# A change to a kernel

A Trainium2 kernel in raw Bass. Each change is traced through the code before it is run; then its result is given, and at the end why.

## The inputs

From the reference program:

~~~python
kernel_name = 'mk_early_fusion_embed_d2_tok_img1024_r4_9e9d65'
~~~

The reference program's inputs, by name, type and shape:

~~~text
x: float32 [32, 3, 128, 128]
x_txt: int32 [32, 128]
L0_tok_W: float32 [768, 256]
L0_tok_b: float32 [256]
L0_txt_weight: float32 [50257, 256]
L0_attn_wq: float32 [256, 256]
L0_attn_wk: float32 [256, 256]
L0_attn_wv: float32 [256, 256]
L0_ffn_w_up: float32 [1024, 256]
L0_ffn_w_down: float32 [256, 1024]
L1_attn_omega: float32 [1, 1, 512]
L1_attn_Win: float32 [1024, 256]
L1_attn_Wl: float32 [512, 512]
L1_attn_bl: float32 [512]
L1_attn_Wv: float32 [512, 512]
L1_attn_bv: float32 [512]
L1_attn_Wout: float32 [256, 512]
L1_ffn_router_indices: int32 [512, 2]
L1_ffn_routing_weights: float32 [512, 8]
L1_ffn_gate_up_proj: float32 [8, 256, 512]
L1_ffn_gate_up_proj_bias: float32 [8, 512]
L1_ffn_down_proj: float32 [8, 256, 256]
L1_ffn_down_proj_bias: float32 [8, 256]
~~~

## The kernel

This version passes the check below. Parts that the changes do not touch are left out, as marked.

~~~python
from contextlib import ExitStack
import concourse.bass as bass
from concourse import mybir
ALU = mybir.AluOpType
ACT = mybir.ActivationFunctionType
F32 = mybir.dt.float32
F32R = mybir.dt.float32r
I32 = mybir.dt.int32
U32 = mybir.dt.uint32
AX_X = mybir.AxisListType.X
P = 128
NB = 32
D = 256
DC = D // P
N_IMG = 64
N_TXT = 128
T = N_IMG + N_TXT
KP = 3 * 16 * 16
KPC = KP // P
FF = 1024
FC = FF // P
G = NB // 2
TILES = 3
GT = TILES * P
DI = 512
IC = DI // P
C_DECAY = 8.0
# ... lines 28 to 31 left out
MT = 512
LIMIT = 7.0
ALPHA = 1.702
def wait(eng, sem, count):
    if isinstance(count, int) and count <= 0:
        return
    eng.wait_ge(sem, count)
# ... lines 39 to 43 left out
def part_a(nc, W, io, consts):
    with ExitStack() as ctx:
        def sb(name, shape, dt=F32):
            return ctx.enter_context(nc.sbuf_tensor(name, shape, dt))
        def sem(name):
            return ctx.enter_context(nc.semaphore(name))
        stage = sb("weight_stage", [P, 4 * DI])
# ... lines 51 to 59 left out
        mask = sb("causal_mask", [P, TILES, D])
        patches = sb("patches", [P, KPC, P])
        pat_h, pat_l = sb("patches_hi", [P, KPC, P], F32R), sb("patches_lo", [P, KPC, P], F32R)
        emb = sb("embedded", [P, 2, TILES, D])
        stats, moments = sb("ln_stats", [P, TILES, 6]), sb("ln_moments", [P, TILES, 2])
        ve, rstd = sb("ln_var_eps", [P, TILES]), sb("ln_rstd", [P, TILES])
        xn = sb("x_normed", [P, TILES, D])
        xT_h, xT_l = sb("xT_hi", [P, DC, GT], F32R), sb("xT_lo", [P, DC, GT], F32R)
        tT_h, tT_l = sb("tT_hi", [P, DC, GT], F32R), sb("tT_lo", [P, DC, GT], F32R)
        v_h, v_l = sb("v_hi", [P, TILES, D], F32R), sb("v_lo", [P, TILES, D], F32R)
        prob = sb("probs", [P, TILES, D])
# ... lines 71 to 76 left out
        den2, scale2 = sb("ln2_den", [P, TILES]), sb("ln2_scale", [P, TILES])
# ... lines 78 to 81 left out
        warm = sb("exp_table_warm", [P, 1])
        sqsum = sb("gelu_sq_sum", [P, GT])
        act_h, act_l = sb("gelu_hi", [P, FC, GT], F32R), sb("gelu_lo", [P, FC, GT], F32R)
# ... lines 85 to 90 stand in the diff
        XT = ps[:, 0:2, :]
        SC = ps[:, 2:4, :].rearrange("p a b -> p (a b)")
        VO = ps[:, 4:6, :].rearrange("p a b -> p (a b)")
        ident, ones, halfpow = consts.ident, consts.ones, consts.halfpow
        s = {}
        for name in """tern_in stage_in0 stage_in1 ids_in0 ids_in1 w_hi w_lo w_abs_parts w_abs w_alpha w_alpha_ps w_sum w_sign const_in mask_zero mask_ready
                merge_ps qk_in qk_ready
                patch_in patch_hi patch_lo tok_done emb_img text_in0 text_in1 ln_stats ln_aggr ln_ve ln_rstd ln_out xT_done
# ... lines 99 to 105 stand in the diff
        chunks = []
        for src, hi, lo in ((io["tokW"], tok_h, tok_l), (io["wvT"], wv_h, wv_l), (io["WinT"], W.in_h, W.in_l),
                            (io["WoutT"], W.out_h, W.out_l)):
            cols = flat(hi).shape[1]
            for a in range(0, cols, 1024):
                b = min(cols, a + 1024)
                chunks.append((src[:, a:b], flat(hi)[:, a:b], flat(lo)[:, a:b], b - a))
# ... lines 113 to 121 stand in the diff
                  "patch_split": 3, "gather": 3}
        def run(eng, piece, prepare=None):
            def step(g, sl, half):
                if prepare is not None and isinstance(g, int):
                    prepare(g)
                for kind, k in order:
                    off = offset.get(kind, 1)
# ... lines 129 to 154 left out
        ids_in = [s["ids_in0"], s["ids_in1"]]
        stage_half = [stage[:, 0:1024], stage[:, 1024:2048]]
# ... lines 157 to 162 stand in the diff
                        sp.wait_ge(s["w_lo"], n - 1)
                    if n in (3, 4):
                        sp.wait_ge(s["w_sum"], 4)
                    sp.dma_start(stage_half[n % 2][:, 0:cols], src).then_inc(stage_in[n % 2], 16)
                if g == -3:
                    sp.dma_start(wq, io["wq"]).then_inc(s["qk_in"], 16)
                    sp.dma_start(wk, io["wk"]).then_inc(s["qk_in"], 16)
                    sp.dma_start(bias_tok[:], io["tokb"]).then_inc(s["const_in"], 16)
                for n in tern_of.get(g, ()):
                    sp.wait_ge(s["w_lo"], 3)
                    wait(sp, s["w_sum"], 2 * n)
                    sp.dma_start(stage[:], tern[n][0]).then_inc(s["tern_in"], 16)
            def piece(kind, k, n, sl, half):
                if kind == "patch_load":
                    wait(sp, s["patch_lo"], n)
                    wait(sp, s["patch_hi"], n)
                    sp.dma_start(patches[:], io["patches"][n]).then_inc(s["patch_in"], 16)
                if kind == "ids_load":
                    wait(sp, text_in[sl], 32 * half)
                    sp.dma_start(ids[:, sl, :], io["ids"][n]).then_inc(ids_in[sl], 16)
                if kind == "h2" and k == TILES - 1:
                    sp.wait_ge(s["h2_done"], TILES * (n + 1))
                    for j in range(2):
                        sp.dma_start(io["h2"][2 * n + j, 0:N_IMG, :],
# ... lines 187 to 192 stand in the diff
            nc.gpsimd.memset(mask[:], 0.0).then_inc(s["mask_zero"], 1)
            pool.wait_ge(s["mask_zero"], 1)
            nc.gpsimd.affine_select(out=mask[:, 0, :], in_=mask[:, 0, :], compare_op=ALU.is_ge, fill=MASKED,
# ... lines 196 to 205 left out
            def piece(kind, k, n, sl, half):
# ... lines 207 to 230 left out
                if kind == "rscale":
                    pool.wait_ge(s["ms_done"], n + 1)
                    wait(pool, s["rden_done"], n)
                    nc.gpsimd.tensor_tensor(rms[:], ms[:], halfpow[:, 0, 0:TILES], ALU.pow).then_inc(s["rms_done"], 1)
                if kind == "root2":
# ... lines 236 to 238 left out
                    nc.gpsimd.tensor_scalar(pair[:, 1, :], moments2[:, :, 1], LN_EPS, None,
                                            ALU.add).then_inc(s["ln2_pair"], 1)
                    pool.wait_ge(s["ln2_pair"], n + 1)
                    nc.gpsimd.tensor_tensor(roots[:], pair[:], halfpow[:, 0:1, 0:TILES].to_broadcast([P, 2, TILES]),
                                            ALU.pow).then_inc(s["ln2_roots"], 1)
            run(pool, piece)
# ... lines 245 to 250 stand in the diff
                    nc.scalar.activation(hi_, stage_half[n % 2][:, 0:cols], ACT.Copy).then_inc(s["w_hi"], 1)
                if g == -3:
                    sc.wait_ge(s["merge_ps"], 1)
                    nc.scalar.activation(qk_h[:], SC[:, 0:DC * D].rearrange("p (a b) -> p a b", a=DC), ACT.Copy,
                                         scale=float(D) ** -0.5).then_inc(s["qk_ready"], 1)
            def hi(out, in_, done, got, freed, n):
                sc.wait_ge(got, n + 1)
                wait(sc, freed, n)
                nc.scalar.activation(out, in_, ACT.Copy).then_inc(done, 1)
# ... lines 260 to 269 left out
            def piece(kind, k, n, sl, half):
                if kind == "gelu":
# ... lines 272 to 275 left out
                    nc.scalar.activation(act[:, k % DEEP, :], ps[:, 6 + k % 2, 0:GT], ACT.Gelu).then_inc(s["gelu_done"], 1)
                    if k:
# ... lines 278 to 283 stand in the diff
                if kind == "exp":
                    sc.wait_ge(s["negmax_done"], n + 1)
                    wait(sc, s["rinv_done"], n)
                    for i in range(TILES):
                        last = nc.scalar.activation(prob[:, i, :], prob[:, i, :], ACT.Exp, bias=negmax[:, i:i + 1],
# ... lines 289 to 306 left out
        def _(v):
            def ternary(n):
# ... lines 309 to 313 left out
                nc.vector.tensor_reduce(absum[:, n:n + 1], abparts[:], AX_X, ALU.add).then_inc(s["w_abs"], 1)
                v.wait_ge(s["w_alpha_ps"], n + 1)
                nc.vector.tensor_scalar(half_alpha[:, n:n + 1], ps[:, 7, n:n + 1], 0.5 / (D * FF), None,
                                        ALU.mult).then_inc(s["w_alpha"], 1)
                v.wait_ge(s["w_alpha"], n + 1)
                for part in range(2):
# ... lines 320 to 322 left out
                    nc.vector.tensor_scalar(tern_tmp, stage[:, col], -1.0, half_alpha[:, n:n + 1], ALU.mult,
                                            ALU.is_gt).then_inc(s["w_sign"], 1)
                    v.wait_ge(s["w_sign"], k + 1)
                    last = nc.vector.scalar_tensor_tensor(out=out[:, col], in0=stage[:, col],
# ... lines 327 to 333 stand in the diff
                    nc.vector.tensor_tensor(lo_, stage_half[n % 2][:, 0:cols], hi_.bitcast(F32),
                                            ALU.subtract).then_inc(s["w_lo"], 1)
                if g == -3:
                    v.wait_ge(s["qk_ready"], 1)
                    nc.vector.scalar_tensor_tensor(out=qk_l[:], in0=SC[:, 0:DC * D].rearrange("p (a b) -> p a b", a=DC),
                                                   scalar=float(D) ** -0.5, in1=qk_h[:].bitcast(F32), op0=ALU.mult,
                                                   op1=ALU.subtract).then_inc(s["qk_ready"], 1)
                    v.wait_ge(s["const_in"], 16)
                    v.wait_ge(s["mask_ready"], 1)
            def lo(out, in_, hi_, got, done, n):
                v.wait_ge(got, n + 1)
                nc.vector.tensor_tensor(out, in_, hi_, ALU.subtract).then_inc(done, 1)
            def piece(kind, k, n, sl, half):
# ... lines 347 to 370 left out
                if kind == "pT_split":
                    lo(pT_l[:], ps[:, 0:2, :].rearrange("p a b -> p (a b)")[:, 0:5 * P]
                       .rearrange("p (a b) -> p a b", a=5), pT_h[:].bitcast(F32), s["pT_hi"], s["pT_lo"], n)
                    nc.vector.reciprocal(rinv[:], rowsum[:]).then_inc(s["rinv_done"], 1)
                if kind == "patch_split":
                    v.wait_ge(s["patch_in"], 16 * (n + 1))
                    wait(v, s["tok_done"], n)
# ... lines 378 to 383 stand in the diff
                    settle(v)
                    for i in range(TILES):
                        last = nc.vector.tensor_tensor_reduce(prob[:, i, :], SC[:, i * D:(i + 1) * D], mask[:, i, :],
                                                              1.0, MASKED, ALU.add, ALU.max, rowmax[:, i:i + 1])
                    last.then_inc(s["max_done"], 1)
                    v.wait_ge(s["max_done"], n + 1)
                    nc.vector.tensor_scalar(negmax[:], rowmax[:], -1.0, None, ALU.mult).then_inc(s["negmax_done"], 1)
                if kind == "emb":
                    v.wait_ge(s["tok_done"], n + 1)
                    wait(v, s["h1_done"], n - 1)
                    nc.vector.tensor_tensor(emb[:, sl, 0, :], ps[:, 2, 0:D], bias_tok[:], ALU.add).then_inc(s["emb_img"], 1)
# ... lines 395 to 435 left out
                    nc.vector.tensor_scalar(rden[:], rms[:], RMS_EPS, None, ALU.add).then_inc(s["rden_done"], 1)
# ... lines 437 to 459 left out
        def _(pe):
            def prepare(g):
                if g == -3:
# ... lines 463 to 467 left out
                    last.then_inc(s["merge_ps"], 1)
# ... lines 469 to 474 left out
            def turn(x, done):
                for i in range(TILES):
                    for c in range(DC):
                        last = nc.tensor.transpose(XT[:, c, i * P:(i + 1) * P], x[:, i, c * P:(c + 1) * P], ident[:])
                last.then_inc(done, 1)
            def keys(x, k, i):
                if i < 2:
# ... lines 482 to 487 stand in the diff
                                     stop=True).then_inc(s["w_alpha_ps"], 1)
                if kind == "up":
                    if k < 2:
                        wait(pe, s["h2_done"], TILES * n - 1 + k)
# ... lines 492 to 587 left out
def part_b(nc, W, io, consts):
    TT = T // 4
    R_RES, R_RING = 12, 4
    SQRT_HALF = 0.5 ** 0.5
    with ExitStack() as ctx:
# ... lines 593 to 606 stand in the diff
        stats, moments = sb("B_stats", [P, 6]), sb("B_moments", [P, 2])
        ve, nmean = sb("B_var_eps", [P, 1]), sb("B_minus_mean", [P, 1])
        rstd, shift = sb("B_rstd", [P, 2]), sb("B_shift", [P, 2])
        xn = sb("B_normed", [P, 2, D])
        x_h, x_l = sb("B_x_hi", [P, 2, DC, P], F32R), sb("B_x_lo", [P, 2, DC, P], F32R)
        u2 = sb("B_log_decay", [P, DI])
# ... lines 613 to 615 left out
        stage = sb("B_stage", [P, 2, 4, DI])
# ... lines 617 to 622 left out
        ps = ctx.enter_context(nc.psum_tensor("psB", [P, 8, 512], F32))
        U, LAM, DRIVE, GATE = range(4)
        TURN, OUT, STATE, DOT = 3, 4, 5, 7
        def bank(what, j):
            return (4 * j + "l v xi z".split().index(what)) % 3
        def state(j, k):
            return ps[:, STATE + j % 2, k * P:(k + 1) * P]
        def previous(j, k):
            return state(j, k - 1) if k else state(j - 1, 3)
# ... lines 632 to 639 stand in the diff
        res_in = [ctx.enter_context(nc.semaphore("B_res_in%d" % q)) for q in range(8)]
        arrived = [ctx.enter_context(nc.semaphore("B_arrived%d" % q)) for q in range(4)]
        stored = [ctx.enter_context(nc.semaphore("B_stored%d" % q)) for q in range(4)]
# ... lines 643 to 647 left out
        def wait_stored(eng, j):
            if j >= 0:
                eng.wait_ge(stored[j % 4], 16 * (j // 4 + 1))
# ... lines 651 to 659 left out
            return 0 <= j < TT
        FIRST, LAST = -5, TT + 3
# ... lines 662 to 675 stand in the diff
                    j = i - 2
                    wait_stored(sp, j - 4)
                    sp.wait_ge(s["res"], j + 1)
                    sp.dma_start(io["out"][:, 4 * j:4 * j + 4, :], res[:, j % R_RES, :]).then_inc(stored[j % 4], 16)
                if has(i + 9):
                    load(i + 9)
                if has(i + 2):
# ... lines 683 to 687 left out
                    for g in range(IC):
                        sp.dma_start(ring[g * NB:(g + 1) * NB, j % R_RING].rearrange("b r w c -> b (r w c)"),
                                     stage[:, j % 2, :, g * P:(g + 1) * P]).then_inc(arrived[j % 4], 16)
# ... lines 691 to 693 left out
        def _(pool):
# ... lines 695 to 699 left out
            for i in range(FIRST, LAST):
# ... lines 701 to 712 left out
                if has(i + 1):
# ... lines 714 to 716 left out
                    nc.gpsimd.tensor_tensor(lu[:, j % 2], ring[:, j % R_RING, :, LAM, :], ring[:, j % R_RING, :, U, :],
                                            ALU.mult).then_inc(s["lu"], 1)
                if has(i + 5):
# ... lines 720 to 722 left out
                    nc.gpsimd.tensor_scalar(nmean[:], moments[:, 0:1], -1.0, None, ALU.mult).then_inc(s["ve"], 1)
# ... lines 724 to 727 left out
                    pool.wait_ge(s["rstd"], j + 1)
                    nc.gpsimd.tensor_tensor(shift[:, j % 2:j % 2 + 1], nmean[:], rstd[:, j % 2:j % 2 + 1],
# ... lines 730 to 755 stand in the diff
                    j = i + 2
                    sc.wait_ge(s["z"], j + 1)
                    wait(sc, s["gate"], j)
                    nc.scalar.activation(th_z[:], ps[:, bank("z", j), :], ACT.Tanh, scale=0.5).then_inc(s["tanh_z"], 1)
# ... lines 760 to 766 stand in the diff
                    wait(sc, s["y"], j - 1)
                    nc.scalar.activation(hs[:, j % 2].rearrange("p a b -> p (a b)"), ps[:, STATE + j % 2, :],
                                         ACT.Copy).then_inc(s["hs"], 1)
                if has(i + 3):
                    j = i + 3
                    sc.wait_ge(s["l"], j + 1)
                    nc.scalar.activation(ps[:, bank("l", j), :], ps[:, bank("l", j), :], ACT.Tanh,
                                         scale=0.5).then_inc(s["tanh_l"], 1)
                if has(i + 4):
                    j = i + 4
                    wait(sc, s["xT"], j - 1)
                    sc.wait_ge(s["shift"], j + 1)
                    nc.scalar.activation(xn[:, j % 2, :], res[:, j % R_RES, :], ACT.Identity,
                                         scale=rstd[:, j % 2:j % 2 + 1],
# ... lines 781 to 787 left out
                if has(i - 1):
# ... lines 789 to 791 left out
                    nc.scalar.activation(y_h[:, j % 2].rearrange("p a b -> p (a b)"), ps[:, TURN, :],
                                         ACT.Copy).then_inc(s["y_hi"], 1)
                if has(i + 4):
                    j = i + 4
                    wait(sc, s["z"], j - 1)
                    sc.wait_ge(s["xT"], j + 1)
                    nc.scalar.activation(x_h[:, j % 2], XT, ACT.Copy).then_inc(s["x_hi"], 1)
                if has(i + 3):
# ... lines 800 to 802 left out
                    nc.scalar.activation(stage[:, j % 2, U, :], ps[:, bank("v", j), :], ACT.Copy,
                                         scale=rs[:, j % 2:j % 2 + 1]).then_inc(s["u"], 1)
                    sc.wait_ge(s["log_decay"], j + 1)
                    nc.scalar.activation(stage[:, j % 2, LAM, :], u2[:], ACT.Exp).then_inc(s["lam"], 1)
                    if has(j + 1):
# ... lines 808 to 850 stand in the diff
                j, k = t // 4, t % 4
                if k == 0:
# ... lines 853 to 855 left out
                nc.vector.tensor_tensor_reduce(prod[:], ring[:, j % R_RING, k, U, :], previous(j, k), 1.0, 0.0, ALU.mult,
                                               ALU.add, part[:, t % 2:t % 2 + 1]).then_inc(s["scan"], 1)
                nc.vector.tensor_tensor(state(j, k), ring[:, j % R_RING, k, LAM, :], previous(j, k),
                                        ALU.mult).then_inc(s["scan"], 1)
                v.wait_ge(s["scan"], decayed(t))
                nc.vector.tensor_tensor(state(j, k), state(j, k), ring[:, j % R_RING, k, DRIVE, :],
                                        ALU.subtract).then_inc(s["scan"], 1)
# ... lines 863 to 874 left out
            for i in range(FIRST, LAST):
# ... lines 876 to 878 left out
                if has(i - 2):
                    j = i - 2
                    v.wait_ge(s["wout"], j + 1)
                    nc.vector.scalar_tensor_tensor(out=res[:, j % R_RES, :], in0=ps[:, OUT, 0:D], scalar=0.5,
                                                   in1=res[:, j % R_RES, :], op0=ALU.mult,
                                                   op1=ALU.add).then_inc(s["res"], 1)
                if has(i + 2):
                    j = i + 2
                    v.wait_ge(s["tanh_z"], j + 1)
                    nc.vector.scalar_tensor_tensor(out=stage[:, j % 2, GATE, :], in0=th_z[:], scalar=1.0,
                                                   in1=ps[:, bank("z", j), :], op0=ALU.add,
                                                   op1=ALU.mult).then_inc(s["gate"], 1)
# ... lines 891 to 899 stand in the diff
                    wait(v, s["aggr"], j)
                    wait_res_in(v, j)
# ... lines 902 to 906 left out
                if has(i - 1):
                    j = i - 1
                    v.wait_ge(s["y_hi"], j + 1)
                    nc.vector.tensor_tensor(y_l[:, j % 2].rearrange("p a b -> p (a b)"), ps[:, TURN, :],
                                            y_h[:, j % 2].rearrange("p a b -> p (a b)").bitcast(F32),
                                            ALU.subtract).then_inc(s["y_lo"], 1)
                if has(i + 4):
                    j = i + 4
                    v.wait_ge(s["x_hi"], j + 1)
                    nc.vector.tensor_tensor(x_l[:, j % 2], XT, x_h[:, j % 2].bitcast(F32),
                                            ALU.subtract).then_inc(s["x_lo"], 1)
                step(i, 3)
                if has(i + 3):
                    j = i + 3
                    v.wait_ge(s["lam"], j + 1)
                    if j == 0:
                        nc.vector.tensor_scalar(stage[:, 0, LAM, :], stage[:, 0, LAM, :], first[:], None,
                                                ALU.mult).then_inc(s["first_ready"], 1)
                        v.wait_ge(s["first_ready"], 2)
                    v.wait_ge(s["xi"], j + 1)
                    nc.vector.scalar_tensor_tensor(out=stage[:, j % 2, DRIVE, :], in0=stage[:, j % 2, LAM, :], scalar=1.0,
                                                   in1=ps[:, bank("xi", j), :], op0=ALU.subtract,
# ... lines 929 to 953 stand in the diff
                                                 (x_l[:, j % 2, c, :], hi[:, c, :]))]
                for n, (a, b) in enumerate(terms):
                    last = nc.tensor.matmul(out, a, b, start=(not biased and ks[0] == 0 and n == 0),
                                            stop=(ks[-1] == DC - 1 and n == len(terms) - 1),
# ... lines 958 to 1015 left out
def part_c(nc, io, consts):
    MQ = MT // P
    SLOTS = 4
    with ExitStack() as ctx:
        def sb(name, shape, dt=F32):
            return ctx.enter_context(nc.sbuf_tensor(name, shape, dt))
        ident, halfpow = consts.ident, consts.halfpow
        acc, xn = sb("C_residual", [P, MQ, D]), sb("C_normed", [P, MQ, D])
# ... lines 1024 to 1032 left out
        raw = sb("C_raw", [P, 2, 6 * D])
        w_h, w_l = sb("C_w_hi", [P, SLOTS, 6 * D], F32R), sb("C_w_lo", [P, SLOTS, 6 * D], F32R)
        gate, up, th, glu = (sb("C_" + x, [P, 2, MT]) for x in ("gate", "up", "tanh", "glu"))
        a_h, a_l = sb("C_act_hi", [P, 2, 2, MT], F32R), sb("C_act_lo", [P, 2, 2, MT], F32R)
        ps = ctx.enter_context(nc.psum_tensor("psC", [P, 8, 512], F32))
# ... lines 1038 to 1046 left out
        raw_in = [s["raw_in0"], s["raw_in1"]]
        next_split = {0: 3, **{e: e + 2 for e in range(2, E_N - 2)}}
        rows = io["out"].rearrange("b t d -> (b t) d")[0:MT, :].rearrange("(q p) d -> p q d", p=P)
# ... lines 1050 to 1063 left out
        def _(pool):
            def split(e):
                pool.wait_ge(s["w_hi"], e + 1)
                nc.gpsimd.tensor_tensor(w_l[:, e % SLOTS, :], raw[:, e % 2, :], w_h[:, e % SLOTS, :].bitcast(F32),
                                        ALU.subtract).then_inc(s["w_lo"], 1)
# ... lines 1069 to 1081 left out
        def _(sc):
            def split(e):
                sc.wait_ge(raw_in[e % 2], 16 * (e // 2 + 1))
                if e >= SLOTS:
                    sc.wait_ge(s["down"], MQ * (e - SLOTS + 1))
                nc.scalar.activation(w_h[:, e % SLOTS, :], raw[:, e % 2, :], ACT.Copy).then_inc(s["w_hi"], 1)
# ... lines 1088 to 1180 left out
        def _(pe):
# ... lines 1182 to 1204 left out
            def down(e):
# ... lines 1206 to 1215 left out
            for e in range(E_N):
# ... lines 1217 to 1223 left out
                if e >= 2:
                    down(e - 2)
            down(E_N - 2)
            down(E_N - 1)
def program(nc, io):
    with ExitStack() as ctx:
# ... lines 1230 to 1241 stand in the diff
            @block.gpsimd
# ... lines 1243 to 1249 stand in the diff
                nc.gpsimd.affine_select(out=consts.ident[:], in_=consts.ident[:], compare_op=ALU.not_equal, fill=1.0,
                                        base=0, pattern=[[-1, P]], channel_multiplier=1).then_inc(made, 1)
                pool.wait_ge(made, 1)
        part_a(nc, W, io, consts)
        part_b(nc, W, io, consts)
        part_c(nc, io, consts)
def kernel(x, x_txt, L0_tok_W, L0_tok_b, L0_txt_weight, L0_attn_wq, L0_attn_wk, L0_attn_wv, L0_ffn_w_up,
# ... lines 1257 to 1262 left out
    def rows(a):
# ... lines 1264 to 1268 left out
    vectors = np.stack([np.asarray(a).reshape(IC, P).T for a in (L1_attn_omega, L1_attn_bl, L1_attn_bv)], axis=1)
# ... lines 1270 to 1289 left out
    io, ins = {}, {}
    for name, a in arrays.items():
        a = np.ascontiguousarray(np.asarray(a))
        ins[f"in_{name}"] = a
        io[name] = nc.dram_tensor(f"in_{name}", a.shape, mybir.dt.from_np(a.dtype), kind="ExternalInput").ap()
    io["wq"] = io["wq"].rearrange("p (k n) -> p k n", k=DC)
    io["wk"] = io["wk"].rearrange("p (k n) -> p k n", k=DC)
    io["h2"] = nc.dram_tensor("layer0_out", (NB, T, D), F32, kind="Internal").ap()
    io["out"] = nc.dram_tensor("out_dram", (NB, T, D), F32, kind="ExternalOutput").ap()
# ... lines 1299 to 1301 left out
~~~

## The check

Each version is built for the chip and then run in the instruction-level simulator with its race detector on. The run must end, and the outputs must be finite and agree with the reference within bounds. A version can fail by a data race, a semaphore race, a deadlock, NaN or inf, wrong values, a read of memory that it has not written, or a refusal by the build. The simulator fills memory that was never written with NaN and refuses most reads of bytes that still belong to an earlier tile.

## Change 1, to the kernel above

~~~diff
--- before.py
+++ after.py
@@ -85,6 +85,13 @@
         flat_act = act[:].rearrange("p a b -> p (a b)")
         wq, wk = (flat_act[:, i * DC * D:(i + 1) * DC * D].rearrange("p (a b) -> p a b", a=DC) for i in range(2))
         tern_tmp = sq[:].rearrange("p a b -> p (a b)")[:, 0:1024]
+        vec, soft = sb("channel_vectors", [P, 3, IC]), sb("softplus", [P, 7, IC])
+        raw_l = stage[:].rearrange("p (a b) -> p a b", a=IC)
+        flat = lambda t: t[:].rearrange("p a b -> p (a b)")
+        raw_in = [flat(patches)[:, 0:DI], flat(mask)[:, 0:DI]]
+        flat_emb = emb[:].rearrange("p a b c -> p (a b c)")
+        raw_v = [flat(xn)[:, 0:DI]] + [flat_emb[:, m * DI:(m + 1) * DI] for m in range(3)]
+        nat = [flat(prob)[:, m * D:(m + 1) * D] for m in range(3)] + [flat(xn)[:, DI:DI + D]]
         ms, rms = sb("rms_mean", [P, TILES]), sb("rms_root", [P, TILES])
         rden, rscale = sb("rms_den", [P, TILES]), sb("rms_scale", [P, TILES])
         ps = ctx.enter_context(nc.psum_tensor("psA", [P, 8, 512], F32))
@@ -99,7 +106,8 @@
                 x_hi x_lo t_done t_hi t_lo v_done v_hi v_lo score_done max_done negmax_done exp_done pT_done pT_hi
                 pT_lo pv_done rinv_done h1_done ln2_stats ln2_aggr ln2_pair ln2_roots ln2_den ln2_scale ln2_out
                 x2T_done x2_hi x2_lo up_done gelu_done sq_done ffn_hi ffn_lo ffn_lo_v sqsum_done ss_done ms_done rms_done
-                warmed rden_done rscale_done down_done h2_done stored""".split():
+                warmed rden_done rscale_done down_done h2_done stored
+                vec_in c1 c2 c3 c4 c5 c6 c7 c8 rows_out raw_l_in raw_in raw_v_in nat_ps nat_ready m_ps m_hi m_lo""".split():
             s[name] = sem("A_" + name)
         def flat(t):
             return t[:].rearrange("p a b -> p (a b)")
@@ -113,9 +121,10 @@
         tern = [(io["upT"], 0, flat(up_w)), (io["downT"], 1, flat(dn_w))]
         block = ctx.enter_context(nc.Block())
         order = """ids_load exp tok ternary.0 up.0 up.1 pT patch_split patch_load emb pT_split root1 gelu.0 v v_split
-                gelu.1 up.2 up.3 gelu.2 add.1 apply1 pv up.4 gelu.3 add.2 xT gelu.4 up.5 x_split ternary.1 gelu.5 up.6
-                add.3 up.7 gelu.6 gelu.7 exp_table t h1 root2 gather t_split add.4 add.5 down.0 down.1 score
-                scale2 add.6 add.7 x2T ss down.2 max x2_split rscale h2.0 h2.1 h2.2""".split()
+                merge.0 gelu.1 up.2 up.3 gelu.2 add.1 apply1 pv merged.0 up.4 gelu.3 add.2 merge.1 xT gelu.4 up.5 x_split ternary.1
+                gelu.5 merged.1 up.6 add.3 up.7 merge.2 gelu.6 gelu.7 merged.2 exp_table t h1 root2 gather t_split add.4 add.5
+                merge.3 down.0 down.1 merged.3 score scale2 add.6 add.7 x2T ss merge.4 down.2 max x2_split merged.4 rscale
+                h2.0 h2.1 h2.2""".split()
         order = [(w.split(".")[0], int((w + ".0").split(".")[1])) for w in order]
         offset = {"up": 0, "gelu": 0, "add": 0, "down": 0, "ss": 0, "rscale": 0, "h2": 0, "tok": 2, "emb": 2, "root1": 2, "apply1": 2,
                   "xT": 2, "x_split": 2, "t": 2, "t_split": 2, "score": 2, "max": 2, "ternary": 2, "patch_load": 4, "ids_load": 3,
@@ -157,6 +166,25 @@
         @block.sync
         def _(sp):
             def prepare(g):
+                if g == -4:
+                    sp.dma_start(vec[:], io["vectors"]).then_inc(s["vec_in"], 16)
+                if g == 1:
+                    sp.wait_ge(s["c8"], 1)
+                    sp.dma_start(W.rows[0].rearrange("(k m p) -> p k m", p=P, k=3), vec[:],
+                                 allow_slow_non_contiguous=True).then_inc(s["rows_out"], 16)
+                if g == G - 4:
+                    sp.wait_ge(s["w_lo"], len(chunks))
+                    sp.dma_start(stage[:], io["WlT"]).then_inc(s["raw_l_in"], 16)
+                if g == G - 2:
+                    sp.wait_ge(s["patch_lo"], G)
+                    sp.wait_ge(s["max_done"], G)
+                    sp.wait_ge(s["xT_done"], G)
+                    for c in range(DC):
+                        sp.dma_start(raw_in[c], io["WinT"][:, 2 * DI * c:2 * DI * c + DI]).then_inc(s["raw_in"], 16)
+                    sp.dma_start(raw_v[0], io["WvT"][:, 0:DI]).then_inc(s["raw_v_in"], 16)
+                if g == G - 1:
+                    sp.wait_ge(s["h1_done"], G)
+                    sp.dma_start(flat_emb, io["WvT"][:, DI:4 * DI]).then_inc(s["raw_v_in"], 16)
                 for n in chunks_of.get(g, ()):
                     src, _, _, cols = chunks[n]
                     if n >= 2:
@@ -187,6 +215,7 @@
                                      h[j * N_IMG:(j + 1) * N_IMG, sl, 0, :]).then_inc(s["stored"], 16)
                         sp.dma_start(io["h2"][2 * n + j, N_IMG:T, :], h[:, sl, 1 + j, :]).then_inc(s["stored"], 16)
             run(sp, piece, prepare)
+            sp.wait_ge(s["rows_out"], 16)
             sp.wait_ge(s["stored"], 64 * G)
         @block.gpsimd
         def _(pool):
@@ -245,6 +274,11 @@
         @block.scalar
         def _(sc):
             def prepare(g):
+                if g == -1:
+                    sc.wait_ge(s["c1"], 1)
+                    nc.scalar.activation(soft[:, 1, :], soft[:, 0, :], ACT.Exp, scale=-1.0).then_inc(s["c2"], 1)
+                    sc.wait_ge(s["c3"], 1)
+                    nc.scalar.activation(soft[:, 3, :], soft[:, 2, :], ACT.Ln).then_inc(s["c4"], 1)
                 for n in chunks_of.get(g, ()):
                     _, hi_, _, cols = chunks[n]
                     sc.wait_ge(stage_in[n % 2], 16 * (n // 2 + 1))
@@ -278,6 +312,16 @@
                         square(n, k - 1)
                     if k == FC - 1:
                         square(n, k)
+                if kind == "merged" and isinstance(n, int) and n == G - 1:
+                    if k == 0:
+                        sc.wait_ge(s["nat_ps"], 1)
+                        nc.scalar.activation(flat(prob)[:, 0:DI], ps[:, 2, :], ACT.Copy)
+                        nc.scalar.activation(nat[2], ps[:, 3, 0:D], ACT.Copy)
+                        nc.scalar.activation(nat[3], ps[:, 3, D:2 * D], ACT.Copy).then_inc(s["nat_ready"], 1)
+                    else:
+                        hi_ = (W.l_h, W.v_h)[(k - 1) // 2]
+                        sc.wait_ge(s["m_ps"], k)
+                        nc.scalar.activation(hi_[:, (k - 1) % 2, :], ps[:, 2 + (k - 1) % 2, :], ACT.Copy).then_inc(s["m_hi"], 1)
                 if kind == "exp_table":
                     wait(sc, s["warmed"], n)
                     nc.scalar.activation(warm[:], ones[:, 0:1], ACT.Exp).then_inc(s["warmed"], 1)
@@ -327,7 +371,34 @@
                                                           scalar=half_alpha[:, n:n + 1], in1=tern_tmp,
                                                           op0=ALU.is_gt, op1=ALU.subtract)
                     last.then_inc(s["w_sum"], 1)
+            def softplus():
+                omega = vec[:, 0, :]
+                v.wait_ge(s["vec_in"], 16)
+                nc.vector.scalar_tensor_tensor(out=soft[:, 0, :], in0=omega, scalar=-1.0, in1=omega, op0=ALU.mult,
+                                               op1=ALU.max).then_inc(s["c1"], 1)
+                v.wait_ge(s["c2"], 1)
+                nc.vector.tensor_scalar(soft[:, 2, :], soft[:, 1, :], 1.0, None, ALU.add).then_inc(s["c3"], 1)
+                v.wait_ge(s["c3"], 1)
+                v.wait_ge(s["c4"], 1)
+                nc.vector.tensor_scalar(soft[:, 4, :], soft[:, 2, :], -1.0, None, ALU.add).then_inc(s["c5"], 1)
+                v.wait_ge(s["c5"], 1)
+                nc.vector.tensor_scalar(soft[:, 5, :], soft[:, 4, :], 0.0, None, ALU.is_equal).then_inc(s["c5"], 1)
+                v.wait_ge(s["c5"], 2)
+                nc.vector.tensor_tensor(soft[:, 4, :], soft[:, 4, :], soft[:, 5, :], ALU.add).then_inc(s["c5"], 1)
+                nc.vector.tensor_tensor(soft[:, 3, :], soft[:, 3, :], soft[:, 5, :], ALU.add).then_inc(s["c5"], 1)
+                v.wait_ge(s["c5"], 4)
+                nc.vector.reciprocal(soft[:, 6, :], soft[:, 4, :]).then_inc(s["c6"], 1)
+                nc.vector.tensor_tensor(soft[:, 2, :], soft[:, 1, :], soft[:, 3, :], ALU.mult).then_inc(s["c6"], 1)
+                v.wait_ge(s["c6"], 2)
+                nc.vector.tensor_tensor(soft[:, 0, :], soft[:, 2, :], soft[:, 6, :], ALU.mult).then_inc(s["c7"], 1)
+                v.wait_ge(s["c7"], 1)
+                nc.vector.scalar_tensor_tensor(out=soft[:, 1, :], in0=omega, scalar=0.0, in1=soft[:, 0, :], op0=ALU.max,
+                                               op1=ALU.add).then_inc(s["c7"], 1)
+                v.wait_ge(s["c7"], 2)
+                nc.vector.tensor_scalar(vec[:, 0, :], soft[:, 1, :], -C_DECAY / 2, None, ALU.mult).then_inc(s["c8"], 1)
             def prepare(g):
+                if g == -1:
+                    softplus()
                 for n in chunks_of.get(g, ()):
                     _, hi_, lo_, cols = chunks[n]
                     v.wait_ge(s["w_hi"], n + 1)
@@ -378,6 +449,11 @@
                     nc.vector.tensor_copy(pat_h[:], patches[:]).then_inc(s["patch_hi"], 1)
                 if kind == "ternary" and isinstance(n, int) and n == 0:
                     ternary(k)
+                if kind == "merged" and isinstance(n, int) and n == G - 1 and k:
+                    hi_, lo_ = ((W.l_h, W.l_l), (W.v_h, W.v_l))[(k - 1) // 2]
+                    v.wait_ge(s["m_hi"], k)
+                    nc.vector.tensor_tensor(lo_[:, (k - 1) % 2, :], ps[:, 2 + (k - 1) % 2, :],
+                                            hi_[:, (k - 1) % 2, :].bitcast(F32), ALU.subtract).then_inc(s["m_lo"], 1)
                 if kind == "max":
                     v.wait_ge(s["score_done"], n + 1)
                     wait(v, s["pT_done"], n)
@@ -482,6 +558,26 @@
                     return x[:, k, 0:2 * P]
                 return x[:, k, :].rearrange("p (t c) -> p t c", t=TILES)[:, 0:3:2, :]
             def piece(kind, k, n, sl, half):
+                if kind == "merge" and isinstance(n, int) and n == G - 1:
+                    if k == 0:
+                        pe.wait_ge(s["raw_l_in"], 16)
+                        pe.wait_ge(s["raw_in"], 32)
+                        pe.wait_ge(s["max_done"], G)
+                        for m in range(IC):
+                            for c in range(DC):
+                                last = nc.tensor.transpose(ps[:, 2 + m // 2, (m % 2) * D + c * P:(m % 2) * D + (c + 1) * P],
+                                                           raw_in[c][:, m * P:(m + 1) * P], ident[:])
+                        last.then_inc(s["nat_ps"], 1)
+                    else:
+                        c = (k - 1) % 2
+                        pe.wait_ge(s["nat_ready"], 1)
+                        wait(pe, s["m_lo"], k - 2)
+                        if k == 3:
+                            pe.wait_ge(s["raw_v_in"], 32)
+                        for m in range(IC):
+                            last = nc.tensor.matmul(ps[:, 2 + c, :], nat[m][:, c * P:(c + 1) * P],
+                                                    raw_l[:, m, :] if k < 3 else raw_v[m], start=(m == 0), stop=(m == IC - 1))
+                        last.then_inc(s["m_ps"], 1)
                 if kind == "ternary" and isinstance(n, int) and n == 0:
                     pe.wait_ge(s["w_abs"], k + 1)
                     nc.tensor.matmul(ps[:, 7, k:k + 1], ones[:], absum[:, k:k + 1], start=True,
@@ -593,14 +689,9 @@
         def sb(name, shape, dt=F32):
             return ctx.enter_context(nc.sbuf_tensor(name, shape, dt))
         ident, ones, halfpow = consts.ident, consts.ones, consts.halfpow
-        vec = sb("B_channel_vectors", [P, 3, IC])
-        sp_ = sb("B_softplus", [P, 8, IC])
-        raw_in = sb("B_raw_Win", [P, DC, DI])
-        raw_l, raw_v = sb("B_raw_Wl", [P, IC, DI]), sb("B_raw_Wv", [P, IC, DI])
-        nat = sb("B_Win_rows", [P, IC, D])
-        diag = sb("B_diagonals", [P, 3, IC, P])
-        sp_row = sb("B_decay_row", [P, DI])
-        bias_row = sb("B_bias_rows", [P, 2, DI])
+        rows = sb("B_channel_rows", [P, 3, DI])
+        sp_row, l_row, v_row = (rows[:, k, :] for k in range(3))
+        warm = sb("B_table_warm", [P, 1])
         minus = sb("B_minus_same_batch", [P, P])
         first = sb("B_not_first_step", [P, 1])
         res = sb("B_residual", [P, R_RES, D])
@@ -632,8 +723,7 @@
         XT = ps[:, OUT, D:2 * D].rearrange("p (c t) -> p c t", c=DC)
         dot = ps[:, DOT, :]
         s = {}
-        for name in """vec_in raw_in c1 c2 c3 c4 c5 c6 c7 decay_vec nat_ps nat_ready merge_ps m_hi m_lo diag_ready row_ps
-                row_ready minus_zero minus_ready first_ready first_sum h_zero bias_l bias_v
+        for name in """rows_in swept minus_zero first_ready first_sum h_zero bias_l bias_v
                 stats aggr ve rstd shift applied xT x_hi x_lo l v xi z tanh_l log_decay lam vsq rs u drive
                 tanh_z gate lu scan dot hs y yT y_hi y_lo wout res""".split():
             s[name] = ctx.enter_context(nc.semaphore("B_" + name))
@@ -662,14 +752,14 @@
         block = ctx.enter_context(nc.Block())
         @block.sync
         def _(sp):
-            sp.dma_start(vec[:], io["vectors"]).then_inc(s["vec_in"], 16)
-            sp.dma_start(raw_in[:], io["WinT"].rearrange("p (c n) -> p c n", c=DC)[:, :, 0:DI]).then_inc(s["raw_in"], 16)
-            sp.dma_start(raw_l[:].rearrange("p a b -> p (a b)"), io["WlT"]).then_inc(s["raw_in"], 16)
-            sp.dma_start(raw_v[:].rearrange("p a b -> p (a b)"), io["WvT"]).then_inc(s["raw_in"], 16)
             def load(j):
                 wait_stored(sp, j - R_RES)
                 sp.dma_start(res[:, j % R_RES, :], io["h2"][:, 4 * j:4 * j + 4, :]).then_inc(res_in[j % 8], 16)
-            for j in range(4):
+            for j in range(2):
+                load(j)
+            sp.dma_start(rows[:].rearrange("p k c -> p (k c)"),
+                         W.rows.to_broadcast([P, 3 * DI])).then_inc(s["rows_in"], 16)
+            for j in range(2, 4):
                 load(j)
             for i in range(FIRST, LAST):
                 if has(i - 2):
@@ -730,26 +820,12 @@
                                             ALU.mult).then_inc(s["shift"], 1)
         @block.scalar
         def _(sc):
-            sc.wait_ge(s["c1"], 1)
-            nc.scalar.activation(sp_[:, 1, :], sp_[:, 0, :], ACT.Exp, scale=-1.0).then_inc(s["c2"], 1)
-            sc.wait_ge(s["c3"], 1)
-            nc.scalar.activation(sp_[:, 3, :], sp_[:, 2, :], ACT.Ln).then_inc(s["c4"], 1)
-            for h in range(2):
-                sc.wait_ge(s["nat_ps"], h + 1)
-                nc.scalar.activation(nat[:, 2 * h:2 * h + 2, :].rearrange("p a b -> p (a b)"), ps[:, STATE + h, :],
-                                     ACT.Copy).then_inc(s["nat_ready"], 1)
-            for n, hi in enumerate((W.l_h, W.l_h, W.v_h, W.v_h)):
-                sc.wait_ge(s["merge_ps"], n + 1)
-                nc.scalar.activation(hi[:, n % 2, :], ps[:, (3, 7, 0, 1)[n], :], ACT.Copy).then_inc(s["m_hi"], 1)
-            sc.wait_ge(s["row_ps"], 3)
-            nc.scalar.activation(sp_row[:], ps[:, 2, :], ACT.Copy).then_inc(s["row_ready"], 1)
-            for b in range(2):
-                nc.scalar.activation(bias_row[:, b, :], ps[:, STATE + b, :], ACT.Copy).then_inc(s["row_ready"], 1)
-            sc.wait_ge(s["row_ready"], 3)
+            nc.scalar.activation(warm[:], ones[:, 0:1], ACT.Tanh)
             def prefill_l(j):
                 wait(sc, s["u"], j)
-                nc.scalar.activation(ps[:, bank("l", j), :], bias_row[:, 0, :], ACT.Copy).then_inc(s["bias_l"], 1)
-            sc.wait_ge(s["m_lo"], 4)
+                nc.scalar.activation(ps[:, bank("l", j), :], l_row, ACT.Copy).then_inc(s["bias_l"], 1)
+            sc.wait_ge(s["swept"], 2)
+            sc.wait_ge(s["rows_in"], 16)
             prefill_l(0)
             for i in range(FIRST, LAST):
                 if has(i + 2):
@@ -760,7 +836,7 @@
                 if has(i + 3):
                     j = i + 3
                     wait(sc, s["drive"], j)
-                    nc.scalar.activation(ps[:, bank("v", j), :], bias_row[:, 1, :], ACT.Copy).then_inc(s["bias_v"], 1)
+                    nc.scalar.activation(ps[:, bank("v", j), :], v_row, ACT.Copy).then_inc(s["bias_v"], 1)
                 if has(i - 1):
                     j = i - 1
                     sc.wait_ge(s["scan"], decayed(4 * j + 4) if j + 1 < TT else stepped(4 * j + 3))
@@ -808,43 +884,9 @@
                         prefill_l(j + 1)
         @block.vector
         def _(v):
-            v.wait_ge(s["vec_in"], 16)
-            omega = vec[:, 0, :]
-            nc.vector.scalar_tensor_tensor(out=sp_[:, 0, :], in0=omega, scalar=-1.0, in1=omega, op0=ALU.mult,
-                                           op1=ALU.max).then_inc(s["c1"], 1)
             nc.vector.tensor_reduce(first[:], ident[:, 0:P:4], AX_X, ALU.add).then_inc(s["first_sum"], 1)
-            v.wait_ge(s["c2"], 1)
-            nc.vector.tensor_scalar(sp_[:, 2, :], sp_[:, 1, :], 1.0, None, ALU.add).then_inc(s["c3"], 1)
             v.wait_ge(s["first_sum"], 1)
             nc.vector.tensor_scalar(first[:], first[:], -1.0, 1.0, ALU.mult, ALU.add).then_inc(s["first_ready"], 1)
-            v.wait_ge(s["c3"], 1)
-            v.wait_ge(s["c4"], 1)
-            nc.vector.tensor_scalar(sp_[:, 4, :], sp_[:, 2, :], -1.0, None, ALU.add).then_inc(s["c5"], 1)
-            v.wait_ge(s["c5"], 1)
-            nc.vector.tensor_scalar(sp_[:, 5, :], sp_[:, 4, :], 0.0, None, ALU.is_equal).then_inc(s["c5"], 1)
-            v.wait_ge(s["c5"], 2)
-            nc.vector.tensor_tensor(sp_[:, 4, :], sp_[:, 4, :], sp_[:, 5, :], ALU.add).then_inc(s["c5"], 1)
-            nc.vector.tensor_tensor(sp_[:, 3, :], sp_[:, 3, :], sp_[:, 5, :], ALU.add).then_inc(s["c5"], 1)
-            v.wait_ge(s["c5"], 4)
-            nc.vector.reciprocal(sp_[:, 6, :], sp_[:, 4, :]).then_inc(s["c6"], 1)
-            nc.vector.tensor_tensor(sp_[:, 2, :], sp_[:, 1, :], sp_[:, 3, :], ALU.mult).then_inc(s["c6"], 1)
-            v.wait_ge(s["c6"], 2)
-            nc.vector.tensor_tensor(sp_[:, 0, :], sp_[:, 2, :], sp_[:, 6, :], ALU.mult).then_inc(s["c7"], 1)
-            v.wait_ge(s["c7"], 1)
-            nc.vector.scalar_tensor_tensor(out=sp_[:, 1, :], in0=omega, scalar=0.0, in1=sp_[:, 0, :], op0=ALU.max,
-                                           op1=ALU.add).then_inc(s["c7"], 1)
-            v.wait_ge(s["c7"], 2)
-            nc.vector.tensor_scalar(sp_[:, 7, :], sp_[:, 1, :], -C_DECAY / 2, None, ALU.mult).then_inc(s["decay_vec"], 1)
-            v.wait_ge(s["decay_vec"], 1)
-            for n, which in enumerate((sp_[:, 7, :], vec[:, 1, :], vec[:, 2, :])):
-                for m in range(IC):
-                    last = nc.vector.tensor_scalar(diag[:, n, m, :], ident[:], which[:, m:m + 1], None, ALU.mult)
-            last.then_inc(s["diag_ready"], 1)
-            for n, (lo, hi) in enumerate(((W.l_l, W.l_h), (W.l_l, W.l_h), (W.v_l, W.v_h), (W.v_l, W.v_h))):
-                v.wait_ge(s["m_hi"], n + 1)
-                nc.vector.tensor_tensor(lo[:, n % 2, :], ps[:, (3, 7, 0, 1)[n], :], hi[:, n % 2, :].bitcast(F32),
-                                        ALU.subtract).then_inc(s["m_lo"], 1)
-            v.wait_ge(s["row_ready"], 3)
             nc.vector.memset(state(-1, 3), 0.0).then_inc(s["h_zero"], 1)
             v.wait_ge(s["h_zero"], 1)
             def ahead(t):
@@ -891,9 +933,11 @@
                 step(i, 1)
                 if has(i + 3):
                     j = i + 3
+                    if j == 0:
+                        v.wait_ge(s["rows_in"], 16)
                     v.wait_ge(s["tanh_l"], j + 1)
                     wait(v, s["lam"], j)
-                    nc.vector.scalar_tensor_tensor(out=u2[:], in0=ps[:, bank("l", j), :], scalar=1.0, in1=sp_row[:],
+                    nc.vector.scalar_tensor_tensor(out=u2[:], in0=ps[:, bank("l", j), :], scalar=1.0, in1=sp_row,
                                                    op0=ALU.add, op1=ALU.mult).then_inc(s["log_decay"], 1)
                 if has(i + 5):
                     j = i + 5
@@ -929,25 +973,8 @@
                                                    op1=ALU.mult).then_inc(s["drive"], 1)
         @block.tensor
         def _(pe):
-            pe.wait_ge(s["raw_in"], 48)
-            for m in range(IC):
-                for c in range(DC):
-                    last = nc.tensor.transpose(ps[:, STATE + m // 2, (m % 2) * D + c * P:(m % 2) * D + (c + 1) * P],
-                                               raw_in[:, c, m * P:(m + 1) * P], ident[:])
-                if m % 2:
-                    last.then_inc(s["nat_ps"], 1)
-            pe.wait_ge(s["nat_ready"], 2)
-            for n, (raw, c) in enumerate(((raw_l, 0), (raw_l, 1), (raw_v, 0), (raw_v, 1))):
-                for m in range(IC):
-                    last = nc.tensor.matmul(ps[:, (3, 7, 0, 1)[n], :], nat[:, m, c * P:(c + 1) * P], raw[:, m, :],
-                                            start=(m == 0), stop=(m == IC - 1))
-                last.then_inc(s["merge_ps"], 1)
-            pe.wait_ge(s["diag_ready"], 1)
-            for n in range(3):
-                nc.tensor.matmul(ps[:, (2, STATE, STATE + 1)[n], :], ones[:], diag[:, n].rearrange("p a b -> p (a b)"),
-                                 start=True, stop=True).then_inc(s["row_ps"], 1)
-            pe.wait_ge(s["m_lo"], 4)
-            pe.wait_ge(s["row_ready"], 3)
+            for b in range(2):
+                nc.tensor.matmul(ps[:, b, :], W.l_h[:, 0, 0:P], W.l_h[:, 0, :], start=True, stop=True).then_inc(s["swept"], 1)
             pe.wait_ge(s["minus_zero"], 8)
             def project(out, j, hi, lo, biased=False, ks=range(DC)):
                 terms = [t for c in ks for t in ((x_h[:, j % 2, c, :], hi[:, c, :]), (x_h[:, j % 2, c, :], lo[:, c, :]),
@@ -1230,12 +1257,13 @@
         consts, W = Names(), Names()
         def sb(name, shape, dt=F32):
             return ctx.enter_context(nc.sbuf_tensor(name, shape, dt))
-        consts.ident, consts.ones, consts.halves = sb("ident", [P, P]), sb("ones", [P, P]), sb("halves", [P, P])
+        consts.ident, consts.ones = sb("ident", [P, P]), sb("ones", [P, P])
         consts.halfpow = sb("half_powers", [P, 2, 4])
         W.in_h, W.in_l = sb("Win_hi", [P, DC, 2 * DI], F32R), sb("Win_lo", [P, DC, 2 * DI], F32R)
         W.l_h, W.l_l = sb("Wl_Win_hi", [P, DC, DI], F32R), sb("Wl_Win_lo", [P, DC, DI], F32R)
         W.v_h, W.v_l = sb("Wv_Win_hi", [P, DC, DI], F32R), sb("Wv_Win_lo", [P, DC, DI], F32R)
         W.out_h, W.out_l = sb("Wout_hi", [P, IC, D], F32R), sb("Wout_lo", [P, IC, D], F32R)
+        W.rows = nc.dram_tensor("channel_rows", (1, 3 * DI), F32, kind="Internal").ap()
         zeroed = ctx.enter_context(nc.semaphore("ident_zeroed"))
         made = ctx.enter_context(nc.semaphore("consts_made"))
         with nc.Block() as block:
@@ -1243,7 +1271,6 @@
             def _(pool):
                 nc.gpsimd.memset(consts.ident[:], 0.0).then_inc(zeroed, 1)
                 nc.gpsimd.memset(consts.ones[:], 1.0)
-                nc.gpsimd.memset(consts.halves[:], 0.5)
                 nc.gpsimd.memset(consts.halfpow[:, 0, :], 0.5)
                 nc.gpsimd.memset(consts.halfpow[:, 1, :], -0.5)
                 pool.wait_ge(zeroed, 1)
~~~

### Trace

1. Hunks in order.
- Part A buffers: `vec`, `soft`; aliases `raw_l` (stage), `raw_in` (patches, mask), `raw_v` (xn, emb), `nat` (prob, xn).
- New semaphores `vec_in`, `c1`..`c8`, `rows_out`, `raw_l_in`, `raw_in`, `raw_v_in`, `nat_ps`, `nat_ready`, `m_ps`, `m_hi`, `m_lo`.
- `order` gains `merge.0`..`merge.4` and `merged.0`..`merged.4`; `offset` is context only.
- Sync `prepare`: vectors at g=-4, rows out at g=1, WlT into stage at G-4, WinT and the first quarter of WvT at G-2, the rest of WvT at G-1. Final wait on `rows_out`.
- Scalar: Exp and Ln at g=-1; `merged` copies from banks 2, 3.
- Vector: `softplus()` at g=-1; `merged` subtractions.
- Tensor: `merge` transposes and matmuls into banks 2, 3.
- Part B: old setup removed, `rows` loaded by broadcast, `swept` matmuls on banks 0, 1, prefill from `l_row`/`v_row`.
- Program: `halves` removed, DRAM `W.rows` added.

2. Shapes of the aliases. stage is 4*512 = 2048 columns, so `raw_l` is [P,4,512]. patches and mask are 768 columns each, and 0:512 fits. emb is 2*3*256 = 1536 = 3*512, all used by `raw_v[1..3]`. xn is 768 columns: 0:512 for `raw_v[0]`, 512:768 for `nat[3]`. prob is 768 columns: `nat[0..2]`. The later `def flat` does the same as the lambda. No extent is exceeded.

3. Which step does each piece run in? `off = offset.get(kind, 1)`, and `"patch_load": 4` with preparation beginning at g=-4 gives n = g + off. The whole dictionary is printed, ending `"patch_split": 3, "gather": 3}`; it has no `merge` or `merged`. Both therefore take offset 1. With G = 16, `n == G - 1` is n=15 at g=14 = G-2. `down` and `h2` have offset 0, so at g=14 they serve n=14. The remaining lines of `run` are left out, including which g are integers; the end steps must be integers for any merge to happen.

4. softplus at g=-1. Vector waits `vec_in` 16 (issued at g=-4) and raises `c1`; scalar's Exp waits `c1` and raises `c2`; vector's add waits `c2` and raises `c3`; scalar's Ln waits `c3` and raises `c4`. The `c5` waits at 1, 2, 4 match four increments. `c6` reaches 2 and `c7` waits 1, then 2. The write to `vec[:, 0, :]` comes after `c7` 2, when both reads of omega are done. Sync at g=1 waits `c8` 1. The chain closes.

5. Stage reuse at G-4: six chunks (2 for tokW, 1 wvT, 2 WinT, 1 WoutT), and `w_lo` must reach 6. The ternary loads of stage precede the later chunks through `w_sum` 4. Where `chunks_of` puts the last chunk is left out.

6. WinT loads at g=14. `patch_lo` 16: `patch_split` has offset 3, so n=15 is at g=12. `max_done` 16: offset 2, g=13. `xT_done` 16: g=13. All come before g=14 and do not depend on `merge`. Three DMAs go out: `raw_in` reaches 32, `raw_v_in` reaches 16.

7. Tensor at g=14. pT for n=15 is issued before `merge.0`. `merge.0` waits `raw_l_in` 16, `raw_in` 32, `max_done` 16, then does eight transposes into banks 2 and 3 and raises `nat_ps`. The skill page on TensorE states that matmuls complete in program order, so `nat_ps` also covers pT's reads of prob before scalar overwrites it. Scalar's three copies end in `nat_ready` 1.

8. `merge.1` (bank 2) and `merge.2` (bank 3) wait `nat_ready`; `m_lo` counts are -1 and 0, skipped. `merge.3` reuses bank 2 after `m_lo` 1, whose subtraction follows `m_hi` 1, so both reads of bank 2 are over. `merge.4` waits `m_lo` 2 in the same way. The bank reuse among these pieces closes.

9. Can `merge.3` obtain its input? It has `if k == 3: pe.wait_ge(s["raw_v_in"], 32)`. The first 16 come at g=14. The second 16 come from the DMA under `if g == G - 1:`, in sync's `prepare(15)`. `step` calls `prepare(g)` before its own pieces, so sync must first finish every piece of g=14.

10. What holds sync in g=14? The last entry is `h2.2` with offset 0, so n=14: `sp.wait_ge(s["h2_done"], TILES * (n + 1))` = 3*15 = 45. The `up` wait `TILES * n - 1 + k` confirms three increments per pair. Reaching 45 needs all three h2 pieces of n=14, which use the down projections of n=14.

11. Where are these downs on the tensor queue? The order reads `merge.3 down.0 down.1 merged.3 ... merge.4 down.2 ... h2.0 h2.1 h2.2`. At g=14 the tensor queue meets `merge.3` before `down.0` of n=14. A `wait_ge` holds that queue's later instructions, and no earlier piece computes n=14's down, since `down` is offset 0 and each pair needs its own. So `h2_done` stays at or below 42.

12. The cycle: tensor at `merge.3` waits for `raw_v_in` 32; its missing DMA stands behind sync's wait for `h2_done` 45; this needs `down` of n=14, behind `merge.3` on tensor. Could another engine issue that DMA? The only other `raw_v_in` increment printed is the single one at g=14. Could `h1_done` matter? It needs pv of n=15, before `merge.3`, but sync never reaches that wait. Nothing in the cycle depends on timing.

13. Remaining places. The `swept` matmuls in part B read `W.l_h` from part A and initialise banks 0 and 1; bank 0 is filled by scalar after `swept` 2 and before `project` accumulates. `rows_in` 16 gates scalar's first use and vector's first use of `sp_row`; part A's end waits `rows_out` 16, so `W.rows` is written before its load. `l_row` and `v_row` are [P,512] and replace `bias_row` one for one. Whether left-out lines still use `halves` or `minus_ready` cannot be seen. None of part B's instructions is reached before part A stops.

14. Weighing: the alias reuses that could be followed are guarded, and no printed access collides before g=14. The cycle of step 12 is met on every schedule, in part A's last-but-one step. The forecast is a deadlock, with tensor on `raw_v_in` and sync on `h2_done`.

Verdict before the run: it deadlocks (chance of passing: 6 in 100).

### Result

The version deadlocked.

~~~text
DeadlockException: Deadlock detected!
simulate(): machine quiescent with 25 timeline(s) still parked — deadlock:
  Core 0: ACT waits for PE, PE waits for SP, SP waits for DVE, DVE waits for ACT.
  The program has branches, so an instruction said to be still to come may never run.
  Core 0: ACT is stuck at I-1340 (Activation, kernel.py:324): A_m_ps (Sem193) is 2 and must be >= 3. PE I-4269 (Matmult, kernel.py:578) would add 1, but comes 3 instructions after I-4266, where PE is stuck; 1 more instruction would add to it.
  Core 0: PE is stuck at I-4266 (Matmult, kernel.py:578): A
~~~

## Trying a fix

Steps 9 to 12 found it: PE stops at I-4266, `merge.3`'s first matmul, so A_m_ps stays 2 and ACT's `merged.3` lacks 3. The cut line likely names `raw_v_in`. The second `raw_v_in` DMA must precede sync's `h2` wait; the `h1` place suits its `h1_done` guard.

~~~diff
--- before.py
+++ after.py
@@ -183,7 +183,4 @@
                         sp.dma_start(raw_in[c], io["WinT"][:, 2 * DI * c:2 * DI * c + DI]).then_inc(s["raw_in"], 16)
                     sp.dma_start(raw_v[0], io["WvT"][:, 0:DI]).then_inc(s["raw_v_in"], 16)
-                if g == G - 1:
-                    sp.wait_ge(s["h1_done"], G)
-                    sp.dma_start(flat_emb, io["WvT"][:, DI:4 * DI]).then_inc(s["raw_v_in"], 16)
                 for n in chunks_of.get(g, ()):
                     src, _, _, cols = chunks[n]
@@ -209,4 +206,7 @@
                     wait(sp, text_in[sl], 32 * half)
                     sp.dma_start(ids[:, sl, :], io["ids"][n]).then_inc(ids_in[sl], 16)
+                if kind == "h1" and isinstance(n, int) and n == G - 1:
+                    sp.wait_ge(s["h1_done"], G)
+                    sp.dma_start(flat_emb, io["WvT"][:, DI:4 * DI]).then_inc(s["raw_v_in"], 16)
                 if kind == "h2" and k == TILES - 1:
                     sp.wait_ge(s["h2_done"], TILES * (n + 1))
~~~

At g=14 sync reaches `h1` for n=15 before `h2` for n=14. Its `h1_done` 16 needs pv of n=15, queued before `merge.3`, so `raw_v_in` reaches 32 and the downs follow. No count or buffer changes. The risk is a left-out reader of `emb` or `xn`, or a fault in part B that the deadlock hid; the printed guards make a pass likely. Chance of passing: 80 in 100.

The patched version passed the check.

The pass confirms that the ring is gone and that the moved load harms no reader the checker sees; it was not run on a chip. The patch cures the fault and keeps the change. It gives up little: the stores of pair 14 now queue behind the `h1_done` wait. "must precede sync's `h2` wait" is too strong: setting `merge.3`, `merge.4` and their `merged` pieces after `h2.2` in `order` would also break this ring. Moving only `merge.3` behind pair 14's downs would not: vector would still wait in `merged.3`, ahead of its `h2` pieces.

## Why change 1 failed

The rule comes from the code and the message: each queue stays behind its unmet wait, so a wait can be met only by work that does not stand behind it, directly or through another queue. In the printed lines, PE before the change had no wait on a sync load between pair 15's pv and pair 14's downs. The skill page on hangs lists unsatisfiable semaphore waits as a cause, so a chip would hang too (not run).

The trace in hindsight. The forecast was right, for the real cause; steps 9 to 12 decided it. The message closes the ring by a second path that step 12 does not follow: vector waits for scalar and scalar for tensor in `merged.3`, which stands before the `h2` pieces of pair 14. The count at which ACT stopped agrees with step 8, where `merge.1` and `merge.2` complete. Steps 3 and 5 rested in part on left-out lines: the body of `run` and the placement of `chunks_of`. The failing run shows that the merges ran and stopped with A_m_ps at 2; that `merge.3` stands before pair 14's downs is read from `order` and `offset`, not from the message. The patched version settles for the checker that part B's reuses and the removal of `halves` do no harm, which step 13 had left open.

To carry over. When pieces are added to a software-pipelined order with a default offset, work out the step at which each runs and check that the queue which issues the DMA it waits for does so before that queue waits for any work standing behind that piece, directly or through another queue.
